# A change to a kernel

A Trainium2 kernel in raw Bass. Each change is traced through the code before it is run; then its result is given, and at the end why.

## The inputs

The reference program's inputs, by name, type and shape:

~~~text
r_dense_t: float32 [512, 256]
ids: int32 [512, 26]
tbl_0: float32 [1250, 64]
tbl_1: float32 [1250, 64]
tbl_2: float32 [12500, 64]
tbl_3: float32 [125000, 64]
tbl_4: float32 [125000, 64]
tbl_5: float32 [12500, 64]
tbl_6: float32 [125000, 64]
tbl_7: float32 [12500, 64]
tbl_8: float32 [1250, 64]
tbl_9: float32 [12500, 64]
tbl_10: float32 [1000, 64]
tbl_11: float32 [1000, 64]
tbl_12: float32 [1000, 64]
tbl_13: float32 [12500, 64]
tbl_14: float32 [1000, 64]
tbl_15: float32 [12500, 64]
tbl_16: float32 [1000, 64]
tbl_17: float32 [12500, 64]
tbl_18: float32 [1250, 64]
tbl_19: float32 [1000, 64]
tbl_20: float32 [1250, 64]
tbl_21: float32 [1000, 64]
tbl_22: float32 [1000, 64]
tbl_23: float32 [12500, 64]
tbl_24: float32 [1250, 64]
tbl_25: float32 [1250, 64]
W_top1: float32 [768, 512]
b_top1: float32 [512]
W_top2: float32 [512, 256]
b_top2: float32 [256]
W_top3: float32 [256, 1]
L0_rec_Wd: float32 [128, 256]
L0_rec_gd: float32 [128]
L0_rec_bd: float32 [128]
L0_rec_Ws: float32 [128, 64]
L0_rec_gs: float32 [128]
L0_rec_bs: float32 [128]
L0_rec_Wsi: float32 [32, 26]
L0_rec_gsi: float32 [32]
L0_rec_bsi: float32 [32]
L0_rec_Wl: float32 [512, 528]
L0_rec_gl: float32 [512]
L0_rec_bl: float32 [512]
~~~

## The kernel

This version passes the check below. Parts that the changes do not touch are left out, as marked.

~~~python
from contextlib import ExitStack
import concourse.bass as bass
from concourse import mybir
F32 = mybir.dt.float32
BF16 = mybir.dt.bfloat16
F16 = mybir.dt.float16
I32 = mybir.dt.int32
ALU = mybir.AluOpType
ACT = mybir.ActivationFunctionType
AX = mybir.AxisListType
P = 128
B = 512
NF = 26
D = 64
E = 128
PR = 32
DD = 256
MAXD = 512
USED = 384
H1 = 512
H2 = 256
EPS = 1e-5
TILE = 128
NT = B // TILE
HALF = TILE // 2
NCH = HALF * NF // P
UR = 16
UPT = HALF // UR
NU = NT * UPT
CHUNKS = [range(0 if m == 0 else (UR * m * NF - 1) // P + 1, (UR * (m + 1) * NF - 1) // P + 1)
          for m in range(UPT)]
ROWS_OF = [(P * c // NF, (P * c + P - 1) // NF) for c in range(NCH)]
SW = 6
YC = 2 + PR
NG = PR // 4
# ... lines 36 to 42 left out
KD = USED // P
KR = DD // P
KW = KD + KR
KH = H1 // P
# ... lines 47 to 58 left out
def build(nc, table, lookups, starts, pack_a, pack_b, bsrep, wdt, denset, wlt, w1, w2, out):
    with ExitStack() as ctx:
        def sb(name, shape, dt=F32):
            return ctx.enter_context(nc.sbuf_tensor(name, shape, dt))
        def ps(name, shape):
            return ctx.enter_context(nc.psum_tensor(name, shape, F32))
        def sem(name):
            return ctx.enter_context(nc.semaphore(name))
        a_sb = sb("a_sb", [P, NA])
        b_sb = sb("b_sb", [P, NB])
        def pa(name, rows=slice(0, P)):
            lo, hi = COL_A[name]
            return a_sb[rows, lo:hi]
        def pb(name, rows=slice(0, P)):
            lo, hi = COL_B[name]
            return b_sb[rows, lo:hi]
# ... lines 75 to 88 left out
        tt = sb("tt", [P, B, YC])
        zq = [sb(f"zq{i}", [P, ZC, GSL]) for i in range(2)]
        zx = sb("zx", [P, B])
        wl = sb("wl", [P, NG, MAXD])
# ... lines 93 to 104 left out
        w2s = sb("w2s", [P, H1 // P, H2])
        wds = sb("wds", [P, KR, E])
        dts = sb("dts", [P, KR, B])
        dsum = sb("dsum", [P, KH, B])
        wb = sb("wb", [P, NK, MAXD])
        wm = sb("wm", [P, NCH])
        wsel = sb("wsel", [P, NCH, PR])
        sel = sb("sel", [P, NCH, SW, PR])
# ... lines 113 to 119 left out
        bias = sb("bias", [P, PR])
# ... lines 121 to 126 left out
        xnmr = sb("xnmr", [P, NT])
        gibj = sb("gibj", [P, NG])
        gjbi = sb("gjbi", [P, NG])
        gij = sb("gij", [P, NG])
        ost = sb("ost", [P, 6])
# ... lines 132 to 143 stand in the diff
        pw = [ps(f"pw{i}", [P, 512]) for i in range(2)]
        pv = ps("pv", [P, 2, 512])
        pg = ps("pg", [P, 512])
        po = ps("po", [P, 512])
        ph = ps("ph", [P, 512])
# ... lines 149 to 154 stand in the diff
        placed, merged = [sem("placed0"), sem("placed1")], [sem("merged0"), sem("merged1")]
        rows_placed = sem("rows_placed")
        idx_ready = sem("idx_ready")
        gathered = [sem(f"gathered{u}") for u in range(NU)]
        setup_v = sem("setup_v")
        setup_pe = sem("setup_pe")
        setup_a = sem("setup_a")
        tr_done, embt_ready, q_done, prod_ready, var_ready, std_ready, inv_ready, scaled = (
            sem(n) for n in ("tr_done", "embt_ready", "q_done", "prod_ready", "var_ready", "std_ready",
                             "inv_ready", "scaled"))
        contracted, wt_ready, v_done, sq_ready, vary_ready, stdy_ready, invy_ready, t_ready = (
            sem(n) for n in ("contracted", "wt_ready", "v_done", "sq_ready", "vary_ready", "stdy_ready",
                             "invy_ready", "t_ready"))
        gram_done, zq_half, zq_ready, shuffled, z_ready, zx_ready = (
            sem(n) for n in ("gram_done", "zq_half", "zq_ready", "shuffled", "z_ready", "zx_ready"))
# ... lines 170 to 180 stand in the diff
        def h1_sums(t, o):
# ... lines 182 to 191 stand in the diff
            return (pv[:, 0, :], pv[:, 1, :], pg[:, :], ph[:, :])[o]
        def z_out():
            return pg[:, GSL * YC:GSL * YC + (NK + 1) * 2 * UR].rearrange("p (g b) -> p g b", b=2 * UR)
        block = ctx.enter_context(nc.Block())
        def numbered(*names):
            return {n: i + 1 for i, n in enumerate(names)}
        V = numbered(
            "wsum1", "wmean1", "wsc", "selsum", "selmean", "selc", "g2", "sel0", "wvf", "wsum", "wsumsum",
            "wmean", "rest0", "xst", "xmv", "xinv", "xnmr", "g31", "bscol", "bias", "sel", "gibj", "gjbi", "gij", "mxi", "mxj", "mxs", "mxx",
# ... lines 201 to 210 stand in the diff
            sp.dma_start(a_sb[:, :], pack_a).then_inc(ld_a, 16)
            sp.dma_start(wds[:, :, :], wdt).then_inc(ld_x, 16)
            sp.dma_start(dts[:, :, :], denset).then_inc(ld_dt, 16)
            sp.dma_start(b_sb[:, :], pack_b).then_inc(ld_b, 16)
            sp.dma_start(rest[:, 0:E], bsrep).then_inc(ld_bs, 16)
            sp.dma_start(w1s[:, KD:KW, :], w1[:, KD:KW, :]).then_inc(ld_wr, 16)
            sp.wait_ge(ld_wr, 16)
            for g in range(NG):
                if g >= 2:
                    sp.wait_ge(ld_wl[g % 2], 16 * (g // 2))
                sp.dma_start(wl[:, g, :], wlt[:, g, :]).then_inc(ld_wl[g % 2], 16)
            for q in range(4):
                if q < 2:
                    sp.wait_ge(ld_wl[q], 16 * 4)
                else:
                    sp.wait_ge(placed[q % 2], 16)
                n, lo = (NK, NK) if q < 3 else (NK - 1, NK + 1)
                at = PR * ((q + 1) % 4)
                sp.dma_start(wb[PR * q:PR * q + PR, 0:n, :], wlt[at:at + PR, lo:lo + n, :]).then_inc(placed[q % 2], 16)
            sp.wait_ge(placed[0], 16 * 2)
            sp.dma_start(wb[3 * PR:P, NK - 1, :], wlt[3 * PR:P, NG - 1, :]).then_inc(placed[0], 16)
            for q in range(4):
                if q < 2:
                    sp.wait_ge(placed[q], 16 * (3 - q))
                else:
                    sp.wait_ge(merged[q % 2], 16)
                lo = 0 if q < 3 else 1
                at = PR * ((q + 1) % 4)
                sp.dma_start(mw[PR * q:PR * q + PR, 0:NK, :], wlt[at:at + PR, lo:lo + NK, :]).then_inc(merged[q % 2], 16)
            for r in range(NM - 1):
                at = PR * ((r + 1) % 4) + NM
                sp.dma_start(wb[r:P:PR, 0:NK, :], wlt[at:at + NM, (r + 1) // 4, :].rearrange("(g q) d -> q g d", q=4)
                             ).then_inc(rows_placed, 16)
            sp.wait_ge(gathered[5], 16 * kof(5)[1])
            for c in range(KD):
                if c:
                    sp.wait_ge(ld_w1, 16 * c)
# ... lines 248 to 263 stand in the diff
                k0, nk = kof(u)
                for k in range(k0, k0 + nk):
# ... lines 266 to 273 stand in the diff
                k0, nk = kof(u)
                pe.wait_ge(gathered[u], 16 * nk)
                if u:
                    pe.wait_ge(prod_ready, u)
                else:
                    pe.wait_ge(ld_a, 16)
                for c in range(nk // 2):
                    mm = pe.transpose(pq[:, c * P:(c + 1) * P],
                                      emb[:, k0 + 2 * c:k0 + 2 * c + 2, :].rearrange("p s d -> p (s d)"), pa("ident"))
                mm.then_inc(tr_done, 1)
            def quadratic(u):
                pe.wait_ge(embt_ready, u + 1)
                _, nk = kof(u)
                for c in range(nk // 2):
                    mm = pe.matmul(pq[:, c * P:(c + 1) * P], embt[u % 2][:, c * P:(c + 1) * P], g2[:, :],
                                   start=True, stop=True)
                mm.then_inc(q_done, 1)
            def contract(u):
                t, m = divmod(u, UPT)
                pe.wait_ge(scaled, u + 1)
                if u < 2:
                    pe.wait_ge(setup_v, V["sel"] if u else V["bias"])
                if u:
                    pe.wait_ge(wt_ready, u)
                for c in CHUNKS[m]:
                    b0, b1 = ROWS_OF[c]
                    k = (t * NCH + c) * 2
                    lhs = emb[:, k:k + 2, :].rearrange("p s d -> p (s d)")
                    for mm_ in (m, m + 1):
# ... lines 303 to 305 left out
                        mm = pe.matmul(pw[(t * UPT + mm_) % 2][:, (lo - UR * mm_) * PR:(hi - UR * mm_) * PR],
                                       lhs, sel[:, c, lo - b0:hi - b0, :].rearrange("p j q -> p (j q)"),
                                       start=(mm_ > m or (m == 0 and c == 0)), stop=True, skip_group_check=True)
                mm.then_inc(contracted, 1)
            def expand(u):
                pe.wait_ge(wt_ready, u + 1)
                for s in range(2):
                    half = slice(D * s, D * s + D)
                    pe.wait_ge(bias_put, 2 * u + s + 1)
                    pe.matmul(pv[:, s, :], wvf[half, :], wt[u % 2][half, :], start=False, stop=True,
                              skip_group_check=True).then_inc(v_done, 1)
            def gram(u):
                t, m = divmod(u, UPT)
# ... lines 319 to 325 stand in the diff
                    pe.wait_ge(zx_ready, u)
                for s in range(2):
                    for j in range(UR):
                        b = t * TILE + s * HALF + UR * m + j
                        q, slot = j % 4, s * 4 + j // 4
                        mm = pe.matmul(pg[32 * q:32 * q + 32, slot * YC:(slot + 1) * YC],
                                       tt[:, b, 0:PR], tt[:, b, :], start=True, stop=True)
                mm.then_inc(gram_done, 1)
            def shuffle(u):
# ... lines 335 to 339 left out
                for q in range(4):
                    eye = pa("ident")[:, 32 * q:32 * q + 32]
                    for j in range(4):
                        n = NK + 1 if j < 2 else NK
                        mm = pe.matmul(out[32 * j:32 * j + 32, 0:n, q:2 * UR:4], eye,
                                       zq[u % 2][:, j:j + 4 * n - 3:4, :], start=True, stop=True)
                mm.then_inc(shuffled, 1)
            def flat_linear(t, g):
# ... lines 348 to 352 left out
                        pe.wait_ge(setup_v, V["mw"])
                if g < NK:
                    pe.matmul(po[:, :], zs[t % 2][:, g, :], mw[:, g, :], start=(g == 0), stop=False)
                else:
# ... lines 357 to 363 stand in the diff
                pe.wait_ge(zn_ready, t + 1)
                for c in range(KD):
                    mm = pe.transpose(po[:, c * P:(c + 1) * P], zn[:, c * P:(c + 1) * P], pa("ident"))
                mm.then_inc(znt_done, 1)
# ... lines 368 to 381 stand in the diff
                    if t == 0:
                        pe.wait_ge(ld_w1, 16 * KD)
                    else:
                        pe.wait_ge(y_ready, t)
                for c in range(KD):
                    mm = pe.matmul(h1_sums(t, o), w1s[:, c, o * P:(o + 1) * P], znt[:, c, :],
                                   start=(c == 0), stop=(c == KD - 1), skip_group_check=True)
# ... lines 389 to 394 stand in the diff
                    pe.wait_ge(znt_ready, t + 1)
                for o in range(KH):
                    mm = pe.matmul(h1_sums(t, o), w1s[:, c, o * P:(o + 1) * P], znt[:, c, :],
                                   start=False, stop=(c == KD - 1), skip_group_check=True)
                    if c == KD - 1:
# ... lines 400 to 423 stand in the diff
                pe.transpose(po[:, 0:P], wsc[:, :], pa("ident")).then_inc(setup_pe, 1)
            def g_product():
                pe.wait_ge(setup_a, AS["wsce"])
                pe.matmul(po[:, 0:P], wsce[:, :], wsce[:, :], start=True, stop=True).then_inc(setup_pe, 1)
            def x_product():
# ... lines 429 to 431 left out
                for t in range(NT):
                    for c in range(KR):
                        mm = pe.matmul(po[:, t * E:(t + 1) * E], dts[:, c, t * TILE:(t + 1) * TILE], wds[:, c, :],
                                       start=(c == 0), stop=(c == KR - 1))
                mm.then_inc(setup_pe, 1)
            def last_scale():
                pe.wait_ge(ld_b, 16)
                pe.matmul(pw[1][3 * PR:P, 0:1], pb("isi", slice(0, PR))[:, PR - 1:PR].broadcast_to([PR, PR]),
                          pb("gi", slice(0, PR)), start=True, stop=True).then_inc(setup_pe, 1)
            def bias_column():
                pe.wait_ge(ld_bs, 16)
                pe.matmul(pw[0][:, 0:1], rest[0:1, 0:E], pb("one", slice(0, 1)), start=True, stop=True
                          ).then_inc(setup_pe, 1)
            def dense_rows(o):
                if o == 0:
                    pe.wait_ge(ld_wr, 16)
                for c in range(KR):
                    mm = pe.matmul(d_bank(o), w1s[:, KD + c, o * P:(o + 1) * P], dts[:, c, :],
                                   start=(c == 0), stop=(c == KR - 1))
                mm.then_inc(dense_done, 1)
            def x_transposes():
                pe.wait_ge(setup_a, AS["xn"])
                for t in range(NT):
                    mm = pe.transpose(po[:, t * TILE:(t + 1) * TILE], xn[:, t, :], pa("ident"))
# ... lines 456 to 462 stand in the diff
                if part == 0:
                    pe.wait_ge(setup_a, AS["xs"])
                    pe.wait_ge(setup_v, V["mx"])
                if part % 2 == 0:
                    pe.wait_ge(ld_wl[0], 16 * (part + 2))
                    pe.wait_ge(ld_wl[1], 16 * (part + 2))
                for g in range(GP * part, GP * part + GP):
                    mm = pe.matmul(ph[:, :], mx[:, g, :], wl[:, g, :], start=(g == 0), stop=(g == NG - 1))
                if part == ZX_PARTS - 1:
                    mm.then_inc(setup_pe, 1)
# ... lines 473 to 479 left out
            for i in range(-2, NU + 1):
                t, k = i // UPT - 1, i % UPT
                inner = 0 <= t < NT - 2
                if 0 < i < NU:
                    expand(i)
                if i == NU - 2:
                    flat_linear(NT - 2, 4)
                if 0 <= i - 1 < NU:
                    gram(i - 1)
                if i == 0:
                    zx_weights(1)
# ... lines 491 to 496 stand in the diff
                    x_sums()
                    expand(0)
                if 0 <= t and k == 1:
                    flat_linear(t, 2)
                if 0 < t and k == 2:
                    top2(t - 1, 2)
                    top2(t - 1, 3)
# ... lines 504 to 506 left out
                if inner and k == 3:
                    top1(t, 0)
                if i == NU - 1:
                    z_transposes(NT - 2)
                if 0 <= i + 2 < NU:
                    transposes(i + 2)
                if i == -1:
                    zx_weights(0)
                if i == NU:
                    top1(NT - 2, 2)
                    top1(NT - 2, 3)
                if 0 <= i - 1 < NU and not (inner and k == 2):
                    shuffle(i - 1)
                if 0 <= t and k == 1:
                    flat_linear(t, 3)
                if inner and k == 3:
                    top1(t, 1)
                if 0 <= i + 2 < NU:
                    quadratic(i + 2)
                if i == -2:
# ... lines 527 to 530 left out
                    flat_linear(t, 0)
                    flat_linear(t, 1)
                if 0 < t < NT - 1 and k == 0:
                    top2(t - 1, 0)
# ... lines 535 to 542 stand in the diff
                if i == NU - 1:
                    top1(NT - 2, 0)
                    top1(NT - 2, 1)
# ... lines 546 to 568 stand in the diff
                act.wait_ge(tr_done, u + 1)
                if u >= 2:
                    act.wait_ge(q_done, u - 1)
                _, nk = kof(u)
                n = nk // 2 * P
                act.activation(embt[u % 2][:, 0:n], pq[:, 0:n], ACT.Copy).then_inc(embt_ready, 1)
            def std_rows(u):
                k0, nk = kof(u)
                act.wait_ge(var_ready, u + 1)
                act.activation(std[:, k0:k0 + nk], var[:, k0:k0 + nk], ACT.Sqrt, bias=pa("eps")).then_inc(std_ready, 1)
            def wt_copy(u):
# ... lines 580 to 582 left out
                act.activation(wt[u % 2][:, :], pw[u % 2][:, :], ACT.Copy).then_inc(wt_ready, 1)
            def squares(u, s):
# ... lines 585 to 587 left out
                act.activation(sq[:, s, :], pv[:, s, :], ACT.Square, scale=float(PR) ** -0.5).then_inc(sq_ready, 1)
            def std_y(u):
# ... lines 590 to 592 left out
                act.activation(stdy[u % 2][:, :], vary[u % 2][:, :], ACT.Sqrt, bias=pa("eps")).then_inc(stdy_ready, 1)
            def put_bias(u, s):
                if u == 0:
                    act.wait_ge(setup_v, V["bias"])
                    act.wait_ge(dense_ready, s + 1)
                else:
                    act.wait_ge(t_ready, 2 * u - 1 + s)
                act.activation(pv[:, s, :].rearrange("p (b q) -> p b q", q=PR),
                               bias[:, :].unsqueeze(1).broadcast_to([P, UR, PR]), ACT.Copy).then_inc(bias_put, 1)
            def zq_base(u):
# ... lines 603 to 605 left out
                act.activation(zq[u % 2][:, :, :],
                               pg[:, 0:GSL * YC].rearrange("p (l c) -> p c l", c=YC)[:, NM:YC, :], ACT.Copy
                               ).then_inc(zq_half, 1)
            def z_copy(u):
# ... lines 610 to 614 left out
                act.activation(dst, z_out()[:, 0:NK, :].rearrange("p g (s r) -> p g s r", s=2), ACT.Copy
                               ).then_inc(z_ready, 1)
            def zx_copy(u):
                t, m = divmod(u, UPT)
                dst = zx[0:64, t * TILE:(t + 1) * TILE].rearrange("p (s r) -> p s r", s=2)[:, :, UR * m:UR * m + UR]
                if u == 0:
                    act.wait_ge(cleared, 3)
                act.activation(dst, z_out()[0:64, NK, :].rearrange("p (s r) -> p s r", s=2), ACT.Copy
                               ).then_inc(zx_ready, 1)
            def std_o(t):
                act.wait_ge(omv_ready, t + 1)
                act.activation(ostd[:, :], omv[:, 1:2], ACT.Sqrt, bias=pa("eps")).then_inc(ostd_ready, 1)
            def relu1_tile(t):
                act.wait_ge(h1_added, t + 1)
                if t:
                    act.wait_ge(h2_done, t)
                act.activation(h1[:, :, :], h1p[:, :, :], ACT.Relu).then_inc(h1_ready, 1)
            def relu1_last(o):
                t = NT - 1
                if o == 0:
# ... lines 635 to 649 stand in the diff
            def znt_two(c):
                t = NT - 2
                act.wait_ge(znt_done, t + 1)
                act.wait_ge(h1_done, KH * t)
                ins = znt_affine(c, po[:, c * P:(c + 1) * P])
                if c == KD - 1:
                    ins.then_inc(znt_ready, 1)
            def znt_last(c):
                t = NT - 1
                act.wait_ge(znt_done, NT + c)
                act.wait_ge(h1_done, KH * t)
                znt_affine(c, zt_last(c)).then_inc(znt_part, 1)
            def load_table():
                act.wait_ge(ld_a, 16)
                act.activation(ostd[:, :], pa("eps"), ACT.Sqrt).then_inc(setup_a, 1)
            def wsce_copy():
                act.wait_ge(setup_pe, PES["wsct"])
                act.activation(wsce[:, :], po[:, 0:P], ACT.Copy).then_inc(setup_a, 1)
            def dense_copy(o):
# ... lines 669 to 671 left out
                act.activation(dsum[:, o, :], d_bank(o), ACT.Identity, bias=pb("b1")[:, o:o + 1]
                               ).then_inc(dense_ready, 1)
            def std_x():
                act.wait_ge(setup_v, V["xmv"])
                act.activation(xstd[:, :], xmv[:, :, 1], ACT.Sqrt, bias=pa("eps")).then_inc(setup_a, 1)
            def x_norm():
                act.wait_ge(setup_v, V["xnmr"])
                for t in range(NT):
                    last = act.activation(xn[:, t, :], po[:, t * E:(t + 1) * E], ACT.Identity,
                                          bias=xnmr[:, t:t + 1], scale=xinv[:, t:t + 1])
                last.then_inc(setup_a, 1)
            def x_affine():
                act.wait_ge(setup_pe, PES["xt"])
                act.activation(tt[:, :, PR], po[:, :], ACT.Identity, bias=pb("bd"), scale=pb("gd")).then_inc(setup_a, 1)
            def x_sums_copy():
                act.wait_ge(setup_pe, PES["xs"])
                act.wait_ge(cleared, 3)
                act.activation(zx[64:65, :], ph[64:65, 0:B], ACT.Copy).then_inc(setup_a, 1)
            def zx_weights_copy():
                act.wait_ge(setup_pe, PES["wx"])
                act.activation(mw[32:64, NK, :], ph[32:64, :], ACT.Copy).then_inc(setup_a, 1)
                act.activation(mw[64:P, NK, :], ph[64:P, :], ACT.Copy).then_inc(setup_a, 1)
            def scale_x_rows():
                act.wait_ge(setup_v, V["gij"])
                act.wait_ge(ld_wl[0], 16 * 4)
                act.activation(mw[0:PR, NK, :], wl[0:PR, 0, :], ACT.Copy, scale=gij[0:PR, 0:1]).then_inc(setup_a, 1)
            def scale_merged(g):
# ... lines 699 to 702 left out
                act.activation(mw[:, g, :], mw[:, g, :], ACT.Copy, scale=gma[:, g:g + 1]).then_inc(setup_a, 1)
# ... lines 704 to 708 left out
            for i in range(-2, NU + 1):
# ... lines 710 to 717 left out
                if 0 <= i - 1 < NU:
                    zq_base(i - 1)
                if i == NU - 1:
                    znt_two(0)
                    znt_two(1)
                if 0 < i < NU:
                    std_y(i)
                if i == NU - 1:
                    znt_two(2)
                if 0 <= i + 1 < NU:
# ... lines 728 to 737 left out
                if 0 <= i + 2 < NU:
# ... lines 739 to 744 left out
                    put_bias(0, 1)
                    x_norm()
                if 0 <= i - 1 < NU:
                    z_copy(i - 1)
# ... lines 749 to 756 stand in the diff
                if 0 <= i + 2 < NU:
                    std_rows(i + 2)
                if i == -2:
                    x_affine()
                    dense_copy(2)
                    dense_copy(3)
# ... lines 763 to 777 stand in the diff
                k0, nk = kof(u)
                dve.wait_ge(q_done, u + 1)
                if u:
                    dve.wait_ge(var_ready, u)
                dve.tensor_tensor(prod[:, 0:nk * D], pq[:, 0:nk * D],
                                  emb[:, k0:k0 + nk, :].rearrange("p k d -> p (k d)"), ALU.mult
                                  ).then_inc(prod_ready, 1)
                dve.wait_ge(prod_ready, u + 1)
                dve.tensor_reduce(var[:, k0:k0 + nk], prod[:, 0:nk * D].rearrange("p (k d) -> p k d", d=D),
                                  AX.X, ALU.add).then_inc(var_ready, 1)
            def scale_rows(u):
# ... lines 789 to 792 left out
                dve.tensor_tensor(emb[:, k0:k0 + nk, :], emb[:, k0:k0 + nk, :],
                                  inv[:, k0:k0 + nk].unsqueeze(2).broadcast_to([P, nk, D]), ALU.mult
                                  ).then_inc(scaled, 1)
            def var_y(u, s):
# ... lines 797 to 799 left out
                dve.tensor_reduce(vary[u % 2][:, s * UR:(s + 1) * UR], sq[:, s, :].rearrange("p (b q) -> p b q", q=PR),
                                  AX.X, ALU.add).then_inc(vary_ready, 1)
            def scale_y(u, s):
# ... lines 803 to 808 left out
                dve.tensor_tensor(
                    tt[:, b:b + UR, 0:PR], pv[:, s, :].rearrange("p (b q) -> p b q", q=PR),
                    invy[u % 2][:, s * UR:(s + 1) * UR].unsqueeze(2).broadcast_to([P, UR, PR]), ALU.mult
                    ).then_inc(t_ready, 1)
            def zq_merge(u):
                dve.wait_ge(zq_half, u + 1)
                dve.copy_predicated(
                    zq[u % 2][:, 0:NM, :], below[:, :].unsqueeze(2).broadcast_to([P, NM, GSL]),
                    pg[:, 0:GSL * YC].rearrange("p (l c) -> p c l", c=YC)[:, 0:NM, :]).then_inc(zq_ready, 1)
            def stats(t):
                dve.wait_ge(o_done, t + 1)
                dve.bn_stats(ost[:, :], po[:, :]).then_inc(ost_ready, 1)
                dve.wait_ge(ost_ready, t + 1)
                dve.bn_aggr(omv[:, :], ost[:, :]).then_inc(omv_ready, 1)
            def normalise(t):
# ... lines 824 to 826 left out
                dve.tensor_scalar(zn[:, :], po[:, 0:USED], omv[:, 0:1], oinv[:, :], ALU.subtract, ALU.mult
                                  ).then_inc(zn_ready, 1)
            def normalise_last():
# ... lines 830 to 833 left out
                for c in range(KD):
                    dve.tensor_scalar(zn[:, c * P:(c + 1) * P], po[:, c * P:(c + 1) * P], omv[:, 0:1], oinv[:, :],
                                      ALU.subtract, ALU.mult).then_inc(zn_ready, 1)
            def znt_scale_last(c):
                t = NT - 1
                dve.wait_ge(znt_done, NT + c)
# ... lines 840 to 849 stand in the diff
                    dve.wait_ge(h1_done, KH * t)
                for c in range(KD):
# ... lines 852 to 860 stand in the diff
                    dve.wait_ge(setup_v, V[name])
            def row_numbers():
                dve.wait_ge(ld_rel, 16)
# ... lines 864 to 869 stand in the diff
                done("wmean1", dve.tensor_scalar(mean1[:, :], mean1[:, :], 1.0 / E, None, ALU.mult))
                done("wsc", dve.tensor_scalar(wsc[:, :], pa("wst"), mean1[:, :], None, ALU.subtract))
            def centre_wsi():
                wssel = pa("wssel").rearrange("p (c q) -> p c q", q=PR)
                done("selsum", dve.tensor_reduce(wm[:, :], wssel, AX.X, ALU.add))
                done("selmean", dve.tensor_scalar(wm[:, :], wm[:, :], 1.0 / PR, None, ALU.mult))
# ... lines 876 to 882 stand in the diff
                    sel[:, c, :, :], wsel[:, c, :].unsqueeze(2).broadcast_to([P, len(chunks), SW, PR]),
# ... lines 884 to 890 stand in the diff
            def x_stats():
                dve.wait_ge(setup_pe, PES["x"])
                for t in range(NT):
                    last = dve.bn_stats(xst[:, t, :], po[:, t * E:(t + 1) * E])
                done("xst", last)
                for t in range(NT):
                    last = dve.bn_aggr(xmv[:, t, :], xst[:, t, :])
                done("xmv", last)
            def x_factors():
                dve.wait_ge(setup_a, AS["xstd"])
                done("xinv", dve.reciprocal(xinv[:, :], xstd[:, :]))
                done("xnmr", dve.scalar_tensor_tensor(out=xnmr[:, :], in0=xmv[:, :, 0], scalar=-1.0, in1=xinv[:, :],
                                                      op0=ALU.mult, op1=ALU.mult))
            def expand_weights():
                dve.wait_ge(ld_b, 16)
                done("wvf", dve.tensor_tensor(wvf[:, :], wsc[:, :], pb("gsrep"), ALU.mult))
            def wsi_sums():
                dve.wait_ge(ld_b, 16)
                done("wsum", dve.tensor_reduce(wsum[:, :], pb("wsirep").rearrange("p (q n) -> p q n", n=NF),
                                               AX.X, ALU.add))
                done("wsumsum", dve.tensor_reduce(wmean[:, :], wsum[:, :], AX.X, ALU.add))
                done("wmean", dve.tensor_scalar(wmean[:, :], wmean[:, :], 1.0 / PR, None, ALU.mult))
                done("rest0", dve.tensor_scalar(rest[:, E:E + PR], wsum[:, :], wmean[:, :], None, ALU.subtract))
            def bias_rows():
                dve.wait_ge(setup_pe, PES["bs"])
                done("bscol", dve.tensor_copy(bscol[:, :], pw[0][:, 0:1]))
                done("bias", dve.tensor_scalar(bias[:, :], rest[:, E:E + PR], bscol[:, :], None, ALU.mult))
            def z_weights():
                dve.wait_ge(ld_b, 16)
                dve.wait_ge(cleared, 3)
# ... lines 921 to 930 left out
            def merge_mask():
# ... lines 932 to 937 left out
                done("win3", dve.tensor_tensor(win[3][:, 0:NM], w[:, 1:NM + 1], w[:, 9:NM + 9], ALU.add))
                dve.wait_ge(cleared, 3)
                done("below", dve.tensor_copy(below[:, :], win[3][:, 0:NM]))
            def merged_scales():
                gj = pb("gj")
                for q in range(4):
                    rows = slice(PR * q, PR * q + PR)
                    dve.tensor_copy(gpick[rows, :], win[3][rows, q:NM:4])
                    dve.tensor_copy(gsame[rows, :], pb("isi", rows)[:, q:NM:4])
                    if q < 3:
                        dve.tensor_copy(gab[rows, :], gj[PR * q + PR:PR * q + 2 * PR, :])
                done("gab", dve.tensor_copy(gab[3 * PR:P, 0:2 * NK - 1], gj[0:PR, 1:2 * NK]))
                done("gall", dve.tensor_scalar(gab[:, :], gab[:, :], pb("gi"), None, ALU.mult))
                done("gma", dve.tensor_tensor(gma[:, :], gab[:, 0:NK], gpick[:, :], ALU.mult))
                done("gboth", dve.tensor_tensor(gsame[:, :], gsame[:, :], gpick[:, :], ALU.add))
                done("gnone", dve.tensor_scalar(gsame[:, :], gsame[:, :], -1.0, 1.0, ALU.mult, ALU.add))
                done("gmb", dve.tensor_tensor(gmb[:, :], gab[:, NK:2 * NK], gsame[:, :], ALU.mult))
            def last_scale():
                dve.wait_ge(setup_pe, PES["g31"])
                done("g31", needed=False, ins=dve.tensor_copy(gab[3 * PR:P, 2 * NK - 1:2 * NK], pw[1][3 * PR:P, 0:1]))
            def merge_weights():
                for g in range(NK):
                    dve.wait_ge(setup_a, AS[f"m{g}"])
                    done("mw" if g == NK - 1 else f"mw{g}", needed=False, ins=dve.scalar_tensor_tensor(
                        out=mw[:, g, :], in0=wb[:, g, :], scalar=gmb[:, g:g + 1], in1=mw[:, g, :],
                        op0=ALU.mult, op1=ALU.add))
            def add_dense(t):
                dve.wait_ge(h1_done, KH * (t + 1))
                if t:
                    dve.wait_ge(h1_ready, t)
# ... lines 968 to 973 stand in the diff
            spread_wsi()
            expand_weights()
            wsi_sums()
            x_stats()
            x_factors()
            last_scale()
# ... lines 980 to 987 stand in the diff
                    var_y(i, 0)
                    var_y(i, 1)
                if i == -1:
                    var_y(0, 0)
                    var_y(0, 1)
                if 0 <= i - 1 < NU:
                    zq_merge(i - 1)
                if 0 <= t < NT - 2 and k == 2:
                    normalise(t)
                if 0 < i < NU:
                    scale_y(i, 0)
# ... lines 999 to 1004 stand in the diff
                    products(i + 2)
                if i == -1:
                    scale_y(0, 0)
                    scale_y(0, 1)
                if 0 <= i + 2 < NU:
# ... lines 1010 to 1019 left out
                    znt_scale(t)
                if 0 <= t < NT - 2 and k == 3:
                    add_dense(t)
            add_dense(NT - 2)
# ... lines 1024 to 1032 stand in the diff
    import concourse.bacc as _bacc
    from concourse import mybir as _mybir
    from concourse.bass_utils import run_bass_kernel_spmd as _run
    f = {k: _np.asarray(v) for k, v in inputs.items()}
    tables = [f[n] for n in TABLES]
    offsets = _np.concatenate([[0], _np.cumsum([x.shape[0] for x in tables])[:-1]]).astype(_np.int32)
    row = _np.arange(HALF * NF).reshape(NCH, P).T
    rb, rn = row // NF, row % NF
    lookups = f["ids"].reshape(NT, 2, NCH, P).transpose(3, 0, 2, 1)
    starts = _np.broadcast_to(offsets[rn][:, None, :, None], (P, NT, NCH, 2))
    def rep(v):
        return _np.broadcast_to(v.reshape(1, -1), (P, v.size))
# ... lines 1045 to 1055 left out
    cols = {
        "ident": _np.eye(P), "block": block,
# ... lines 1058 to 1060 left out
        "gsrep": rep(f["L0_rec_gs"]), "one": _np.ones((P, 1)), "wsirep": rep(wsi), "mask9": mask9,
# ... lines 1062 to 1078 left out
    wl = _np.where((j_of <= i_of[:, None])[:, :, None], f["L0_rec_Wl"].T[_np.where(j_of <= i_of[:, None], tri, 0)], zero)
# ... lines 1080 to 1099 left out
~~~

## The check

Each version is built for the chip and then run in the instruction-level simulator with its race detector on. The run must end, and the outputs must be finite and agree with the reference within bounds. A version can fail by a data race, a semaphore race, a deadlock, NaN or inf, wrong values, a read of memory that it has not written, or a refusal by the build. The simulator fills memory that was never written with NaN and refuses most reads of bytes that still belong to an earlier tile.

## Change 1, to the kernel above

~~~diff
--- before.py
+++ after.py
@@ -132,12 +132,13 @@
         omv = sb("omv", [P, 2])
         ostd = sb("ostd", [P, 1])
         oinv = sb("oinv", [P, 1])
-        yrow = wl[0:1, 6, :]
+        rep = wl[:, 6, :]
+        ycol = sb("ycol", [P, NT])
         zs = [dts[:, i, :].rearrange("p (g b) -> p g b", b=TILE) for i in range(2)]
         xn = sq[:, 0, :].rearrange("p (t e) -> p t e", e=E)
         h1p = wl[:, 1, :].rearrange("p (o b) -> p o b", b=TILE)
         h1 = wl[:, 2, :].rearrange("p (o b) -> p o b", b=TILE)
-        h2 = wl[:, 3, 0:H2].rearrange("p (o b) -> p o b", b=TILE)
+        h2 = wl[:, 3, 0:H2]
         zn = wl[:, 4, 0:USED]
         znt = wl[:, 5, 0:USED].rearrange("p (c b) -> p c b", b=TILE)
         pq = ps("pq", [P, 4 * P])
@@ -149,6 +150,7 @@
         ld_rel, ld_first, ld_a, ld_b, ld_x, ld_w1, ld_w2, ld_dt, ld_bs, cleared = (
             sem(n) for n in ("ld_rel", "ld_first", "ld_a", "ld_b", "ld_x", "ld_w1", "ld_w2", "ld_dt",
                               "ld_bs", "cleared"))
+        ones_set = sem("ones_set")
         ld_wl = [sem(f"ld_wl{h}") for h in range(2)]
         ld_wr = sem("ld_wr")
         dense_done, dense_ready, h1_added = sem("dense_done"), sem("dense_ready"), sem("h1_added")
@@ -170,11 +172,11 @@
         o_done, ost_ready, omv_ready, ostd_ready, oinv_ready, zn_ready, znt_done, znt_ready = (
             sem(n) for n in ("o_done", "ost_ready", "omv_ready", "ostd_ready", "oinv_ready",
                              "zn_ready", "znt_done", "znt_ready"))
-        h1_done, h1_ready, h2_done, h2_ready, y_done, y_ready = (
-            sem(n) for n in ("h1_done", "h1_ready", "h2_done", "h2_ready", "y_done", "y_ready"))
+        h1_done, h1_ready, h2_done, y_ready = (
+            sem(n) for n in ("h1_done", "h1_ready", "h2_done", "y_ready"))
         stored = sem("stored")
         bias_put = sem("bias_put")
-        znt_part, h2_half = sem("znt_part"), sem("h2_half")
+        znt_part, dense_put, b2_put = sem("znt_part"), sem("dense_put"), sem("b2_put")
         def kof(u):
             t, m = divmod(u, UPT)
             return (t * NCH + CHUNKS[m][0]) * 2, 2 * len(CHUNKS[m])
@@ -182,10 +184,8 @@
             if t == NT - 1:
                 return (pq[:, 0:P], pw[0][:, 0:P], pw[1][:, 0:P], pv[:, 0, 0:P])[o]
             return ph[:, o * P:(o + 1) * P]
-        def h2_sums(t, o):
-            if t == NT - 1:
-                return (ph[:, 0:P], po[:, 0:P])[o]
-            return ph[:, o * P:(o + 1) * P]
+        def h2_sums(t):
+            return (pg if t == NT - 1 else ph)[:, 0:H2]
         def zt_last(c):
             return (pg[:, 0:P], pv[:, 1, 0:P], po[:, 0:P])[c]
         def d_bank(o):
@@ -201,10 +201,10 @@
             "mx", "win0", "win1", "win2", "win3", "below", "gab", "gall", "gma", "gboth",
             "gnone", "gmb", "mw0", "mw1", "mw2", "mw")
         PES = numbered(
-            "wsct", "g", "x", "g31", "bs", "xt", "xs", "wx")
+            "wsct", "g", "x", "g31", "bs", "xt", "xs", "wx", "rep")
         AS = numbered(
             "table", "wsce", "xstd", "xn", "xt", "xs", "xrows", "wx0", "wx",
-            "m0", "m1", "m2", "m3")
+            "rep", "m0", "m1", "m2", "m3")
         @block.sync
         def _(sp):
             sp.dma_start(rel[:, :, :, :], lookups).then_inc(ld_rel, 16)
@@ -248,16 +248,18 @@
                 sp.dma_start(w1s[:, c, :], w1[:, c, :]).then_inc(ld_w1, 16)
             sp.wait_ge(ld_w1, 16 * KD)
             sp.dma_start(w2s[:, :, :], w2).then_inc(ld_w2, 16)
-            sp.wait_ge(y_ready, NT)
-            sp.dma_start(out, yrow[:, :]).then_inc(stored, 16)
-            sp.wait_ge(stored, 16)
+            for t in range(NT):
+                sp.wait_ge(y_ready, t + 1)
+                sp.dma_start(out[:, t * TILE:(t + 1) * TILE].rearrange("o b -> b o"), ycol[:, t:t + 1]
+                             ).then_inc(stored, 16)
+            sp.wait_ge(stored, 16 * NT)
         @block.gpsimd
         def _(pool):
             pool.memset(zx[:, :], 0.0).then_inc(cleared, 1)
             pool.wait_ge(cleared, 1)
+            pool.memset(zx[96:97, :], 1.0).then_inc(cleared, 1)
+            pool.wait_ge(cleared, 2)
             pool.memset(mx[:, :, :], 0.0).then_inc(cleared, 1)
-            pool.wait_ge(cleared, 2)
-            pool.memset(tt[:, :, PR + 1], 1.0).then_inc(cleared, 1)
             pool.wait_ge(cleared, 3)
             pool.wait_ge(idx_ready, 1)
             for u in range(NU):
@@ -266,8 +268,6 @@
                     pool.indirect_dma_start(emb[:, k, :], None, table,
                                             bass.IndirectOffsetOnAxis(ap=idx[:, k:k + 1], axis=0)
                                             ).then_inc(gathered[u], 16)
-                if u == 0:
-                    pool.memset(zx[96:97, :], 1.0).then_inc(cleared, 1)
         @block.tensor
         def _(pe):
             def transposes(u):
@@ -319,7 +319,7 @@
                 pe.wait_ge(t_ready, 2 * u + 2)
                 if u == 0:
                     pe.wait_ge(setup_a, AS["xt"])
-                    pe.wait_ge(cleared, 3)
+                    pe.wait_ge(ones_set, 1)
                     pe.wait_ge(dense_ready, KH)
                 if u:
                     pe.wait_ge(z_ready, u)
@@ -357,7 +357,7 @@
                     pe.wait_ge(zx_ready, UPT * (t + 1))
                     if t == 0:
                         pe.wait_ge(setup_a, AS["wx"])
-                        pe.wait_ge(cleared, 4)
+                        pe.wait_ge(cleared, 3)
                     pe.matmul(po[:, :], zx[:, t * TILE:(t + 1) * TILE], mw[:, g, :], start=False, stop=True
                               ).then_inc(o_done, 1)
             def z_transposes(t):
@@ -368,14 +368,6 @@
             def z_transpose_last(c):
                 pe.wait_ge(zn_ready, NT + c)
                 pe.transpose(zt_last(c), zn[:, c * P:(c + 1) * P], pa("ident")).then_inc(znt_done, 1)
-            def top1_dense():
-                t = NT - 1
-                pe.wait_ge(prod_ready, NU)
-                pe.wait_ge(wt_ready, NU)
-                pe.wait_ge(t_ready, 2 * NU)
-                for o in range(KH):
-                    pe.matmul(h1_sums(t, o), pa("ident"), dsum[:, o, t * TILE:(t + 1) * TILE], start=True, stop=False,
-                              skip_group_check=True)
             def top1(t, o):
                 if o == 0:
                     pe.wait_ge(znt_ready, t + 1)
@@ -389,6 +381,8 @@
                 mm.then_inc(h1_done, 1)
             def top1_last(c):
                 t = NT - 1
+                if c == 0:
+                    pe.wait_ge(dense_put, KH)
                 if c < KD - 1:
                     pe.wait_ge(znt_part, c + 1)
                 else:
@@ -400,24 +394,22 @@
                         mm.then_inc(h1_done, 1)
             def top2(t, c):
                 pe.wait_ge(h1_ready, t + 1 if t < NT - 1 else t + c + 1)
+                if c == 0:
+                    pe.wait_ge(b2_put, t + 1)
                 if t == 0 and c == 0:
                     pe.wait_ge(ld_w2, 16)
-                if t == NT - 1 and c == 0:
-                    pe.wait_ge(y_ready, t)
-                for o in range(H2 // P):
-                    mm = pe.matmul(h2_sums(t, o), w2s[:, c, o * P:(o + 1) * P], h1[:, c, :],
-                                   start=(c == 0 and (o == 0 or t == NT - 1)), stop=(c == KH - 1),
-                                   skip_group_check=True)
-                    if c == KH - 1 and (t == NT - 1 or o == H2 // P - 1):
-                        mm.then_inc(h2_done, 1)
-            def top3(t):
-                pe.wait_ge(h2_ready, t + 1)
-                for c in range(H2 // P):
-                    if t == NT - 1 and c:
-                        pe.wait_ge(h2_half, 1)
-                    mm = pe.matmul(ph[0:1, 0:P], pb("w3")[:, c:c + 1], h2[:, c, :],
-                                   start=(c == 0), stop=(c == H2 // P - 1))
-                mm.then_inc(y_done, 1)
+                mm = pe.matmul(h2_sums(t), h1[:, c, :], w2s[:, c, :], start=False, stop=(c == KH - 1),
+                               skip_group_check=True)
+                if c == KH - 1:
+                    mm.then_inc(h2_done, 1)
+            def last_weights():
+                pe.wait_ge(setup_a, AS["wx"])
+                for i, (col, n) in enumerate((("b2", H2 // P), ("w3", H2 // P))):
+                    for o in range(n):
+                        mm = pe.matmul(ph[:, i * H2 + o * P:i * H2 + (o + 1) * P],
+                                       pb(col)[:, o:o + 1].broadcast_to([P, P]), pa("ident"),
+                                       start=(i == 0 and o == 0), stop=True, skip_group_check=True)
+                mm.then_inc(setup_pe, 1)
             def transpose_ws():
                 pe.wait_ge(ld_a, 16)
                 pe.wait_ge(setup_v, V["wsc"])
@@ -456,7 +448,7 @@
                 mm.then_inc(setup_pe, 1)
             def x_sums():
                 pe.wait_ge(setup_a, AS["xt"])
-                pe.wait_ge(cleared, 3)
+                pe.wait_ge(ones_set, 1)
                 pe.wait_ge(dense_ready, KH)
                 pe.matmul(ph[64:65, 0:B], tt[:, 0, PR + 1:YC], tt[:, :, PR], start=True, stop=True).then_inc(setup_pe, 1)
             def zx_weights(part):
@@ -491,6 +483,8 @@
                     zx_weights(2)
                 if i == 1:
                     zx_weights(3)
+                if i == 3:
+                    last_weights()
                 if 0 <= i + 1 < NU:
                     contract(i + 1)
                 if i == -1:
@@ -535,8 +529,6 @@
                     top2(t - 1, 1)
                 if inner and k == 1:
                     flat_linear(t, 4)
-                if 0 < t and k == 2:
-                    top3(t - 1)
                 if inner and k == 3:
                     top1(t, 2)
                     top1(t, 3)
@@ -546,23 +538,20 @@
             flat_linear(NT - 1, 2)
             flat_linear(NT - 1, 3)
             flat_linear(NT - 1, 4)
-            top1_dense()
             top2(NT - 2, 0)
             top2(NT - 2, 1)
+            top2(NT - 2, 2)
+            top2(NT - 2, 3)
             z_transpose_last(0)
             z_transpose_last(1)
             z_transpose_last(2)
-            top2(NT - 2, 2)
-            top2(NT - 2, 3)
             top1_last(0)
             top1_last(1)
-            top3(NT - 2)
             top1_last(2)
             top2(NT - 1, 0)
             top2(NT - 1, 1)
             top2(NT - 1, 2)
             top2(NT - 1, 3)
-            top3(NT - 1)
         @block.scalar
         def _(act):
             def embt_copy(u):
@@ -635,15 +624,19 @@
                     act.wait_ge(h2_done, t)
                 act.wait_ge(h1_done, KH * t + o + 1)
                 act.activation(h1[:, o, :], h1_sums(t, o), ACT.Relu).then_inc(h1_ready, 1)
-            def relu2(t):
-                act.wait_ge(h2_done, t + 1)
-                for o in range(H2 // P):
-                    last = act.activation(h2[:, o, :], ph[:, o * P:(o + 1) * P], ACT.Relu,
-                                          bias=pb("b2")[:, o:o + 1])
-                last.then_inc(h2_ready, 1)
-            def relu2_last():
-                act.wait_ge(h2_done, NT)
-                act.activation(h2[:, 0, :], h2_sums(NT - 1, 0), ACT.Relu, bias=pb("b2")[:, 0:1]).then_inc(h2_ready, 1)
+            def put_b2(t):
+                if t == 0:
+                    act.wait_ge(setup_a, AS["rep"])
+                act.activation(h2_sums(t), rep[:, 0:H2], ACT.Copy).then_inc(b2_put, 1)
+            def put_dense(o):
+                t = NT - 1
+                if o == 0:
+                    act.wait_ge(prod_ready, NU)
+                    act.wait_ge(t_ready, 2 * NU)
+                act.activation(h1_sums(t, o), dsum[:, o, t * TILE:(t + 1) * TILE], ACT.Copy).then_inc(dense_put, 1)
+            def rep_copy():
+                act.wait_ge(setup_pe, PES["rep"])
+                act.activation(rep[:, :], ph[:, :], ACT.Copy).then_inc(setup_a, 1)
             def znt_affine(c, src):
                 return act.activation(znt[:, c, :], src, ACT.Identity,
                                       bias=pb("bl")[:, c:c + 1], scale=pb("gl")[:, c:c + 1])
@@ -749,8 +742,7 @@
                     zx_copy(i - 1)
                 if 0 < t and k == 0:
                     relu1_tile(t - 1)
-                if 0 < t and k == 2:
-                    relu2(t - 1)
+                    put_b2(t - 1)
                 if -1 <= i and 0 < i + 1 < NU:
                     put_bias(i + 1, 0)
                     put_bias(i + 1, 1)
@@ -763,15 +755,20 @@
                 if i == 1:
                     scale_x_rows()
                     zx_weights_copy()
+                if i == 3:
+                    rep_copy()
+            put_dense(0)
+            put_dense(1)
+            put_dense(2)
+            put_dense(3)
             std_o(NT - 1)
             znt_last(0)
             znt_last(1)
-            relu2(NT - 2)
+            put_b2(NT - 1)
             relu1_last(0)
             relu1_last(1)
             relu1_last(2)
             relu1_last(3)
-            relu2_last()
         @block.vector
         def _(dve):
             def products(u):
@@ -840,10 +837,6 @@
                 dve.wait_ge(h1_done, KH * t)
                 dve.tensor_scalar(znt[:, c, :], zt_last(c), pb("gl")[:, c:c + 1],
                                   pb("bl")[:, c:c + 1], ALU.mult, ALU.add).then_inc(znt_ready, 1)
-            def relu2_half():
-                dve.wait_ge(h2_done, NT + 1)
-                dve.tensor_scalar(h2[:, 1, :], h2_sums(NT - 1, 1), pb("b2")[:, 1:2], 0.0, ALU.add, ALU.max
-                                  ).then_inc(h2_half, 1)
             def znt_scale(t):
                 dve.wait_ge(znt_done, t + 1)
                 if t:
@@ -852,9 +845,14 @@
                     last = dve.tensor_scalar(znt[:, c, :], po[:, c * P:(c + 1) * P], pb("gl")[:, c:c + 1],
                                              pb("bl")[:, c:c + 1], ALU.mult, ALU.add)
                 last.then_inc(znt_ready, 1)
-            def y_copy(t):
-                dve.wait_ge(y_done, t + 1)
-                dve.tensor_copy(yrow[:, t * TILE:(t + 1) * TILE], ph[0:1, 0:P]).then_inc(y_ready, 1)
+            def score(t):
+                if t == 0:
+                    dve.wait_ge(setup_a, AS["rep"])
+                dve.wait_ge(h2_done, t + 1)
+                if t:
+                    dve.wait_ge(y_ready, t)
+                dve.scalar_tensor_tensor(out=h2[:, :], in0=h2_sums(t), scalar=0.0, in1=rep[:, H2:2 * H2],
+                                         op0=ALU.max, op1=ALU.mult, accum_out=ycol[:, t:t + 1]).then_inc(y_ready, 1)
             def done(name, ins, needed=True):
                 ins.then_inc(setup_v, 1)
                 if needed:
@@ -864,6 +862,8 @@
                 dve.wait_ge(ld_first, 16)
                 dve.tensor_tensor(idx[:, :], rel[:, :, :, :].rearrange("p t c s -> p (t c s)"),
                                   first[:, :, :, :].rearrange("p t c s -> p (t c s)"), ALU.add).then_inc(idx_ready, 1)
+            def ones_column():
+                dve.memset(tt[:, :, PR + 1], 1.0).then_inc(ones_set, 1)
             def centre_ws():
                 dve.wait_ge(ld_a, 16)
                 done("wsum1", dve.tensor_reduce(mean1[:, :], pa("wst"), AX.X, ALU.add))
@@ -876,7 +876,9 @@
                 done("selc", dve.tensor_tensor(wsel[:, :, :], wssel,
                                                wm[:, :].unsqueeze(2).broadcast_to([P, NCH, PR]), ALU.subtract))
             def spread_wsi():
-                done("sel0", spread(CHUNKS[0]))
+                for c in CHUNKS[0]:
+                    last = spread([c])
+                done("sel0", last)
             def spread(chunks):
                 c = slice(chunks[0], chunks[-1] + 1)
                 return dve.tensor_tensor(
@@ -884,7 +886,9 @@
                     pa("selmask").rearrange("p (c j) -> p c j", j=SW)[:, c, :].unsqueeze(3)
                     .broadcast_to([P, len(chunks), SW, PR]), ALU.mult)
             def spread_wsi_rest():
-                done("sel", spread(range(CHUNKS[1][0], NCH)))
+                for c in range(CHUNKS[1][0], NCH):
+                    last = spread([c])
+                done("sel", last)
             def g_blocks():
                 dve.wait_ge(setup_pe, PES["g"])
                 done("g2", dve.tensor_tensor(g2[:, :], po[:, 0:P], pa("block"), ALU.mult))
@@ -968,6 +972,7 @@
                 dve.tensor_tensor(h1p[:, :, :], ph[:, :].rearrange("p (o b) -> p o b", b=TILE),
                                   dsum[:, :, t * TILE:(t + 1) * TILE], ALU.add).then_inc(h1_added, 1)
             row_numbers()
+            ones_column()
             centre_ws()
             centre_wsi()
             g_blocks()
@@ -980,8 +985,8 @@
             bias_rows()
             for i in range(-2, NU + 1):
                 t, k = i // UPT - 1, i % UPT
-                if 0 < t and k == 3:
-                    y_copy(t - 1)
+                if 0 < t < NT - 2 and k == 3:
+                    score(t - 1)
                 if i == NU - 1:
                     normalise(NT - 2)
                 if 0 < i < NU:
@@ -999,6 +1004,7 @@
                     scale_y(i, 1)
                 if i == NU - 2:
                     stats(NT - 2)
+                    score(NT - 3)
                 if i == 2:
                     merge_weights()
                 if 0 <= i + 2 < NU:
@@ -1024,9 +1030,8 @@
             stats(NT - 1)
             normalise_last()
             znt_scale_last(2)
-            y_copy(NT - 2)
-            relu2_half()
-            y_copy(NT - 1)
+            score(NT - 2)
+            score(NT - 1)
 TABLES = [f"tbl_{f}" for f in range(NF)]
 def kernel(**inputs):
     import numpy as _np
~~~

### Trace

**Step 1. The diff, in order.**
- `yrow` goes. `rep = wl[:, 6, :]` and `ycol` [P,4] are added, and `h2` becomes a flat [P,256].
- `ones_set`, `dense_put` and `b2_put` are added. `y_done`, `h2_ready` and `h2_half` are removed.
- `h2_sums(t)` is `ph[:, 0:256]`, or `pg[:, 0:256]` for the last tile.
- `PES` gains "rep" at the end. `AS` gains "rep" between "wx" and "m0".
- sync: four column stores replace one row store.
- gpsimd: the `zx[96:97]` memset moves forward, and the `tt` ones column moves to vector.
- tensor: waits move to `ones_set` and `cleared` 3. `top1_dense` and `top3` go. `top2` is transposed with `start=False`. `last_weights` is added at `i == 3`.
- scalar: `put_b2`, `put_dense` and `rep_copy` are added (`rep_copy` at `i == 3`). Both relu2 forms go.
- vector: `score` replaces `y_copy` and `relu2_half`. `ones_column` is added. `spread` runs chunk by chunk.

**Step 2. Cleared and ones.** Are the memsets still covered? The pool increments `cleared` three times: zx zero, zx row 96, mx. Every reader waits for 3, and `flat_linear` now asks for 3 as well. `ones_column` increments `ones_set` once; `gram(0)` and `x_sums` wait for 1. The values 1.0 in `tt[:, :, PR + 1]` are therefore ordered before both readers.

**Step 3. Stores.** `score(t)` writes `ycol[:, t:t+1]` and increments `y_ready`. It first waits `y_ready >= t`, so the count is ordered. The store waits `t + 1`, and the last wait is `16 * NT` = 64. The sizes agree: 128 partitions × 1 into 128 elements of `out`. This closes.

**Step 4. The spread.** `spread([c])` gives the slice `c:c+1`, and `len(chunks)` = 1. The last instruction carries the increment and vector completions are in order on a strict FIFO queue, so one increment per name remains. The count of `setup_v` is unchanged.

**Step 5. The numbering of `setup_a`.** Do the positions in `AS` match the issue order? The new numbers are table 1, wsce 2, xstd 3, xn 4, xt 5, xs 6, xrows 7, wx0 8, wx 9, rep 10, m0 11, m1 12, m2 13, m3 14.

The printed increments are `load_table` 1, `wsce_copy` 1, `std_x` 1, `x_norm` 1, `x_affine` 1, `x_sums_copy` 1, `scale_x_rows` 1, `zx_weights_copy` 2, `scale_merged` one per g (4) and `rep_copy` 1. The total is 14. Without `rep_copy` the most that can be reached is 13.

**Step 6. Who waits for 14, and where?** `merge_weights` runs `for g in range(NK)` with `dve.wait_ge(setup_a, AS[f"m{g}"])`. NK is 4, as the names mw0, mw1, mw2, mw show. The trip g = 3 waits for `setup_a >= 14`.

Vector calls it under `if i == 2: merge_weights()`, and the next printed line is `if 0 <= i + 2 < NU:` with `products(i + 2)`. So `products(4)` is issued only after the wait for 14 is met.

**Step 7. When can `rep_copy` run?** Scalar issues it under `if i == 3`, after `std_rows(i + 2)` of that trip and after everything of trip `i == 2`. Trip 2 contains `std_rows(4)`, which begins `act.wait_ge(var_ready, u + 1)`, that is `var_ready >= 5`.

`var_ready` is raised once per `products(u)`. With `products(0)` to `products(3)` issued by the end of trip i = 1, it stands at 4, and the fifth increment needs `products(4)`.

**Step 8. Can hidden lines open the cycle?** The call sites of `scale_merged` are left out. If they precede `std_rows(4)`, `setup_a` stands at 13 when scalar stops. If they come later, it stands lower.

Neither position yields 14, because `rep_copy` itself has a printed place after `std_rows(4)` in program order. Before the change m3 was 13 and could be met by the thirteen other increments. The cycle is:
- vector waits at 14 before `products(4)`;
- scalar waits for `var_ready` 5 before `rep_copy`;
- the 14th increment is `rep_copy`.

Nothing else increments either semaphore in the printed code. No schedule avoids it, since each engine's instruction stream stops at its own wait.

**Step 9. The tensor side of the same place.** `last_weights` at PE trip 3 waits `setup_a >= AS["wx"]` = 9, which can be met. It does not help, since the copy that follows it is on scalar behind the blocked wait. The wait `AS["rep"]` = 10 is also misplaced: `m0` arrives as the tenth increment when the merged scales run first, so in `put_b2` and `score` it would not stand for `rep_copy`.

**Step 10. Seeds in PSUM.** Does `start=False` add to what scalar wrote? The Trainium skill's page on PSUM says that a starting matmul clears the written bits of the whole 2 KiB bank over its quadrants, and that scalar writes leave the bits alone.

For the last tile, `put_dense(0)` seeds `pq[:, 0:128]`. The last tensor writes there are `quadratic(15)`, with nk // 2 = 3 groups, each `start=True`. The starts at c = 1 and c = 2 leave columns 0 to 127 with clear bits. `top1_last(0)` with `start=False` would overwrite the dense part.

`top1(t, 3)` starts at columns 384 to 511 of `ph` and clears the bits of columns 0 to 255, so the first `top2` overwrites the b2 seed too. That would give finite wrong values unless b2 is zero, and the dense loss for o = 0 would remain.

**Step 11. The other seeds.** `pw[0]` and `pw[1]` get one start per unit, and later pieces fill the columns without another start, so their bits end set, as far as the printed lines show. `pv[:, 0, :]` is written in full by `expand` without a start. Its earlier bank state depends on `d_bank`.

**Step 12. Operands.** `score` takes one PSUM tensor, `h2_sums(t)`, and one SBUF tensor, `rep[:, 256:512]`, both starting at partition 0. That satisfies the limit of one PSUM tensor input. `rep` takes `wl[:, 6, :]`, which `zx_weights` reads; `last_weights` follows those matmuls behind "wx". No refusal shows.

**Step 13. Weighing.** Two faults were found. The lost seeds would give wrong numbers, but only in a run that reaches the top layers of a tile. The wait for `setup_a` 14 stops vector at trip 2, scalar behind `var_ready` 5 in the same trip, and then tensor for want of their results. It is certain on every schedule and is met first. The forecast is a deadlock caused by "rep" standing before "m0" in `AS` while its copy is issued after the merged scales are needed.

Verdict before the run: it deadlocks (chance of passing: 3 in 100).

### Result

The version deadlocked.

~~~text
DeadlockException: Deadlock detected!
simulate(): machine quiescent with 7 timeline(s) still parked — deadlock:
  Core 0: ACT waits for DVE, DVE waits for ACT.
  Core 0: ACT is stuck at I-1981 (Activation, kernel.py:567): var_ready (Sem146) is 4 and must be >= 5. DVE I-2578 (TensorReduce, kernel.py:783) would add 1, but comes 3 instructions after I-2573, where DVE is stuck; 11 more instructions would add to it.
  Core 0: DVE is stuck at I-2573 (TensorScalarPtr, kernel.py:965): setup_a (Sem141) is 13 and must be >= 14. ACT I-2010 (Activation, kernel.py:639) would add 1, but comes 18 instructions after I-1981, where ACT is stuck.
  Core 0: PL is stuck at I-2933 (EventSemaphore, just after kernel.py:268): barrier_Pool_Activation_PE_DVE_SP_gather (Sem96) is 0 and must be >= 4. ACT I-2924 (Drain, just after kernel.py:626) would add 1, but comes 253 instructions after I-1981, where ACT is stuck; 3 more instructions would add to it.
  Core 0: SP is stuck at I-116 (DMACopy, kernel.py:253): y_ready (Sem175) is 0 and must be >= 1. DVE I-2788 (TensorScalarPtr, kernel.py:854) would add 1, but comes 127 instructions after I-2573, where DVE is stuck; 3 more instructions would add to it.
  Core 0: PE is stuck at I-741 (EventSemaphore, just before kernel.py:306): scaled (Sem149) is 4 and must be >= 5. DVE I-2582 (TensorTensor, kernel.py:790) would add 1, but comes 5 instructions after I-2573, where DVE is stuck; 11 more instructions would add to it.
~~~

## Trying a fix

Steps 5 to 8 found it: DVE needs `setup_a` 14 but has 13; ACT needs `var_ready` 5 before `rep_copy`. "rep" must be numbered last. Step 10's lost seeds need set bits in `ph` and `pq`; `pg` columns 128 to 255 share the slip.

~~~diff
--- before.py
+++ after.py
@@ -183,8 +183,8 @@
         def h1_sums(t, o):
             if t == NT - 1:
-                return (pq[:, 0:P], pw[0][:, 0:P], pw[1][:, 0:P], pv[:, 0, 0:P])[o]
+                return (pq[:, 2 * P:3 * P], pw[0][:, 0:P], pw[1][:, 0:P], pv[:, 0, 0:P])[o]
             return ph[:, o * P:(o + 1) * P]
         def h2_sums(t):
-            return (pg if t == NT - 1 else ph)[:, 0:H2]
+            return ph[:, 0:H2]
         def zt_last(c):
             return (pg[:, 0:P], pv[:, 1, 0:P], po[:, 0:P])[c]
@@ -205,5 +205,5 @@
         AS = numbered(
             "table", "wsce", "xstd", "xn", "xt", "xs", "xrows", "wx0", "wx",
-            "rep", "m0", "m1", "m2", "m3")
+            "m0", "m1", "m2", "m3", "rep")
         @block.sync
         def _(sp):
@@ -378,5 +378,5 @@
                 for c in range(KD):
                     mm = pe.matmul(h1_sums(t, o), w1s[:, c, o * P:(o + 1) * P], znt[:, c, :],
-                                   start=(c == 0), stop=(c == KD - 1), skip_group_check=True)
+                                   start=(o == 0 and c == 0), stop=(c == KD - 1), skip_group_check=True)
                 mm.then_inc(h1_done, 1)
             def top1_last(c):
@@ -628,4 +628,6 @@
                 if t == 0:
                     act.wait_ge(setup_a, AS["rep"])
+                if t == NT - 1:
+                    act.wait_ge(y_ready, t)
                 act.activation(h2_sums(t), rep[:, 0:H2], ACT.Copy).then_inc(b2_put, 1)
             def put_dense(o):
~~~

The merged scales now need `setup_a` 10 to 13, which ACT reached without `rep_copy`. One start per `top1` tile leaves all `ph` columns marked, and the last `quadratic` leaves `pq` columns 256 to 383 marked, so the seeds are added to. The last b2 seed waits for `score(NT - 2)`, behind no later ACT work. The untried `accum_out` form remains a risk, but a pass is more likely than not. Chance of passing: 77 in 100.

The patched version passed the check.

The pass confirms that the numbering and the seed edits hold together; no run tested the seed hunks alone, so it does not prove that the seeds were lost, and the patched version was not run on a chip. The patch cures the deadlock. It gives up the separate bank `pg` for the last tile, so `put_b2(NT - 1)` and the `relu1_last` calls behind it wait for `score(NT - 2)`. `quadratic` with one start per unit might be another place to mend `pq`; it was not run.

## Why change 1 failed

A numbered wait must count the increment that its name stands for, and must not count one that the producer can reach only after something the waiting engine does later; `numbered` gives a name its count by its place in the list alone. Before the change the merged scales were the last names of `AS` and nothing that scalar issues later was counted before them, so `merge_weights` could be served. A chip would hang too, since the Trainium skill's page on debugging hangs lists unsatisfiable semaphore waits as a cause; not run there.

The trace in hindsight. Steps 5 to 8 decided it, and they hold. Step 8 left the unseen `scale_merged` call sites open; the message's value for `setup_a` shows that all four had run.

Step 10's second fault is not settled by the runs: the first stopped before the top layers, and the patched version changed numbering and seeds together. Its count holds: `quadratic(15)` has three starts, the last at columns 256 to 383. Step 11 named only `pw` and `pv`; the b2 seed of the last tile in `pg` lies outside both steps. Step 11 also rested partly on `d_bank`, and the patched version passes with the `pw` and `pv` seeds as they stood.

To carry over. When a name is inserted into a list that numbers the increments of one semaphore, compare its place with where the producer issues that increment, and recheck every later name's wait against what the producer itself waits for in between.
